# A change to a kernel

A Trainium2 kernel in raw Bass. Each change is traced through the code before it is run; then its result is given, and at the end why.

## The inputs

From the reference program:

~~~python
kernel_name = 'mk_adaln_ffn_d2_seqx_r4_f05c13'
~~~

The reference program's inputs, by name, type and shape:

~~~text
x: float32 [4, 512, 512]
fside_BxSxS_0: float32 [4, 512, 512]
cond_512: float32 [4, 128]
L0_cond_w: float32 [512]
L0_cond_u: float32 [512]
L0_ffn_gate_w: float32 [2048, 512]
L0_ffn_up_w: float32 [2048, 512]
L0_ffn_down_w: float32 [512, 2048]
L1_cond_w: float32 [512]
L1_cond_u: float32 [512]
L1_ffn_router_w: float32 [512, 8]
L1_ffn_Wa: float32 [8, 512, 128]
L1_ffn_Wb: float32 [8, 128, 512]
~~~

## The kernel

This version passes the check below. Parts that the changes do not touch are left out, as marked.

~~~python
import math
from contextlib import ExitStack
import numpy as np
import concourse.bass as bass
from concourse import mybir
FP32 = mybir.dt.float32
FP16 = mybir.dt.float16
FP8R = mybir.dt.float8e5
ALU = mybir.AluOpType
# ... lines 10 to 16 stand in the diff
    steps = [(u, n // 2 if n < 10 and n % 2 == 0 else None) for n, u in enumerate(weight_units(0))]
    return steps + [(("y", i), None) for i in range(4)]
def batch_steps(weights, following):
    steps, n = [], 0
# ... lines 21 to 34 stand in the diff
    KC = C // P
    NT = T // P
    I = gate_w.shape[0]
    NQ = I // 512
    NE, _, RANK = moe_a.shape
    BLK = 32
    NBLK = 512 // BLK
    assert (NT, KC, NQ, RANK) == (4, 4, 4, P)
    FP8_MAX = 448.0
    EPS = 1e-30
    E30 = float(np.exp(np.float32(30.0)))
    DOWN20 = 2.0 ** -20
    LEAST = 1.125 * 2.0 ** -6
    KY, KW, KH, KM = 8, 10, 10, 8
    PRO = first_steps()
    HEAD = batch_steps(True, True)
    MID = batch_steps(False, True)
    LAST = batch_steps(False, False)
    U_HEAD = len(PRO)
    U_MID = U_HEAD + len(HEAD)
    LM = len(MID)
    def units_before(b):
        return U_HEAD if isinstance(b, int) and b == 0 else (b - 1) * LM + U_MID
# ... lines 58 to 66 left out
    with ctx:
# ... lines 68 to 71 left out
        wg = sb("wg", [P, 2, NQ, KC, 512], FP16)
        wu = sb("wu", [P, 2, NQ, KC, 512], FP16)
        wd = sb("wd", [P, 2, NQ, 4, C], FP16)
# ... lines 75 to 79 left out
        ek = sb("ek", [P, 2, T])
# ... lines 81 to 87 left out
        yT = sb("yT", [P, 2, KC, T], FP16)
# ... lines 89 to 117 left out
        wa = parts_of(wg)[:, :, 0:KC * NE * RANK].rearrange("p a (k n) -> p a k n", k=KC)
        wb = parts_of(wu)[:, :, 0:NE * C].rearrange("p a (e n) -> p a e n", e=NE)
        def raw_at(w, part, at):
            return parts_of(w)[:, part, at:at + 2048].bitcast(FP32)
        wa_raw = [raw_at(w, part, 4096) for w in (wg, wu) for part in range(2)]
# ... lines 123 to 146 left out
        ps_gate, ps_up, ps_t, ps_m = bank("ps_gate"), bank("ps_up"), bank("ps_t"), bank("ps_m")
# ... lines 148 to 156 left out
        s_xnat = sem("s_xnat")
# ... lines 158 to 162 left out
        s_th = sem("s_th")
        s_ek = sem("s_ek")
        s_eu = sem("s_eu")
        s_cd = sem("s_cd")
        s_ln = sem("s_ln")
        s_rd = sem("s_rd")
        s_ytr = sem("s_ytr")
        s_ysrc = sem("s_ysrc")
        s_gate = sem("s_gate")
        s_up = sem("s_up")
        s_silu = sem("s_silu")
        s_h = sem("s_h")
# ... lines 175 to 186 left out
        s_lo = sem("s_lo")
# ... lines 188 to 206 left out
        s_e1 = sem("s_e1")
        s_m = sem("s_m")
        s_mhi = sem("s_mhi")
        s_mlo = sem("s_mlo")
        s_e2 = sem("s_e2")
        s_out = sem("s_out")
        s_outd = sem("s_outd")
        NCD = 15
        NRT = 16
        def part_of(unit, k, part):
            if unit[0] == "w":
                _, m, q, r = unit
                return (wg, wu, wd)[m][:, part, q, :, P * r:P * r + P]
            if unit[0] == "y":
# ... lines 221 to 226 stand in the diff
        def _(sp):
            def load_weight(u, unit):
                _, m, q, r = unit
                if u >= 4:
                    sp.wait_ge(s_qp, u - 3)
                rows = w_drams[m][P * (4 * q + r):P * (4 * q + r + 1), :] if m < 2 else \
                    w_drams[m][P * r:P * (r + 1), 512 * q:512 * (q + 1)]
                sp.dma_start(src[:, u % 4, :], rows).then_inc(s_wload[u % 4], 16)
            def load_cond(j, b, source):
                if not (isinstance(j, int) and j == 0):
                    sp.wait_ge(s_ftr, j * KC)
                    sp.wait_ge(s_xtr, j * KC)
                sp.dma_start(f_nat[:, :, :], f_t[b]).then_inc(s_fnat, 16)
                sp.dma_start(x_nat[:, :, :], source[b]).then_inc(s_xnat, 16)
            def load_residual(j, b, source, done, value):
                if done is not None:
                    sp.wait_ge(done, value)
# ... lines 244 to 246 left out
            for n, (w, u) in enumerate(((w0, u0), (w1, u1))):
# ... lines 248 to 252 left out
            units = [unit for unit, _ in PRO + HEAD]
            for u in range(4):
                load_weight(u, units[u])
            load_residual(0, 0, x_t, None, 0)
            for u in range(4, U_MID):
                if u == U_HEAD:
                    load_cond(1, 1, x_t)
                if units[u][0] == "w":
                    load_weight(u, units[u])
# ... lines 262 to 272 left out
            sp.wait_ge(s_up, 16 * NB - 4)
# ... lines 274 to 291 left out
        def _(pool):
# ... lines 293 to 297 left out
            nc.gpsimd.affine_select(out=ident[:, :], in_=ident[:, :], compare_op=ALU.not_equal, fill=1.0,
                                    base=0, pattern=[[-1, P]], channel_multiplier=1).then_inc(s_const, 1)
            nc.gpsimd.affine_select(out=onehot[:, :, :], in_=onehot[:, :, :], compare_op=ALU.not_equal, fill=1.0,
                                    base=0, pattern=[[-1, NE], [0, P]], channel_multiplier=1).then_inc(s_const, 1)
            nc.gpsimd.affine_select(out=lower[:, :, :], in_=lower[:, :, :], compare_op=ALU.is_gt, fill=0.0,
                                    base=0, pattern=[[1, NE], [-1, NE]], channel_multiplier=0).then_inc(s_const, 1)
# ... lines 304 to 307 left out
            def normalise(u, k, unit):
                pool.wait_ge(s_rinv, u + 1)
                if not (isinstance(u, int) and u < 4):
# ... lines 311 to 313 left out
            def dequantise(u, k):
                pool.wait_ge(s_nq, u + 1)
                at = blocks(qp[:, k % 4, :])
                nc.gpsimd.tensor_tensor(at, at, spread(scale[:, k % 4, :]), ALU.mult).then_inc(s_deq, 1)
            def cond_a(j):
                pool.wait_ge(s_eu, j + 1)
                if not isinstance(j, int):
                    nc.gpsimd.tensor_tensor(gap[:, 1:2], nleast[:, 0:1], nleast[:, 0:1], ALU.add)
                nc.gpsimd.tensor_scalar(eu[:, :], eu[:, :], E30, None, ALU.min).then_inc(s_pu, 1)
                pool.wait_ge(s_pu, j * 2 + 1)
                pool.wait_ge(s_cd, j * NCD + 1)
                nc.gpsimd.tensor_tensor(fT[:, :], eu[:, :], fT[:, :], ALU.mult).then_inc(s_pu, 1)
            def run(steps, base, k0, j0):
                for k, (unit, piece) in enumerate(steps):
# ... lines 328 to 335 stand in the diff
                run(MID, units_before(b), U_MID, b * KC + KC)
            uL = units_before(NB - 1)
            run(LAST, uL, U_MID, NB * KC)
            for n in range(16 - HALF, 16):
                dequantise(uL + n, U_MID + n)
            def low(b, e):
                pool.wait_ge(s_mhi, b * NE + (e + 1))
                nc.gpsimd.tensor_tensor(mT[:, e % 2, 1, :], ms[:, e % 2, :], mT[:, e % 2, 0, :], ALU.subtract)\
# ... lines 344 to 352 stand in the diff
            experts(NB - 1, False)
        @block.scalar
        def _(act):
            act.wait_ge(s_csum, 1)
            nc.scalar.activation(tf[:, :], csum[:, :], ACT.Sigmoid).then_inc(s_tf, 1)
            act.wait_ge(s_par, 5 * 16)
            nc.scalar.activation(ew[:, :, :], wv[:, :, :], ACT.Exp).then_inc(s_dw, 1)
            act.wait_ge(s_dw, 1)
            nc.scalar.activation(dw[:, :, :], ew[:, :, :], ACT.Exp, scale=-1.0).then_inc(s_dw, 1)
            def cond_x(j, c):
                act.wait_ge(s_ftr, j + 1)
# ... lines 364 to 369 stand in the diff
                act.wait_ge(s_fT, j + 1)
# ... lines 371 to 376 stand in the diff
                nc.scalar.activation(rd[:, :], rd[:, :], ACT.Exp, scale=-1.0).then_inc(s_rd, 1)
            def piece_of(layer, j0, c):
                if c < KC:
                    cond_x(j0 + c, c)
                if c > 0:
                    cond_ln(j0 + (c - 1), c - 1)
                if c < KC:
                    cond_e(layer, j0 + c, c)
            def high(u, k, unit, g0):
                act.wait_ge(s_tr, u + 1)
                if unit[0] == "h":
                    n = 4 * unit[1] + unit[2]
                    if not (isinstance(g0, int) and g0 + n < 2):
                        act.wait_ge(s_down, g0 + n - 1)
                nc.scalar.activation(part_of(unit, k, 0), ps_t[:, :].rearrange("p (k t) -> p k t", k=4), ACT.Copy,
                                     scale=-(2.0 ** power_of[unit[0]]))\
                    .then_inc(s_hi, 1)
            def carry(u):
                if not isinstance(u, int):
# ... lines 396 to 405 left out
            def own(u, k, unit, g0, y0):
                if unit[0] == "h":
                    n = 4 * unit[1] + unit[2]
                    act.wait_ge(s_gate, g0 + n + 1)
                    if not (isinstance(g0, int) and g0 + n < 2):
                        act.wait_ge(s_h, g0 + n - 1)
                    nc.scalar.activation(silu[:, n % 2, :], ps_gate[:, :], ACT.Silu, scale=2.0 ** -(KY + KW))\
                        .then_inc(s_silu, 1)
                if unit[0] == "y":
                    act.wait_ge(s_ytr, y0 + unit[1] + 1)
                    act.wait_ge(s_qp, u - 3)
                    nc.scalar.activation(src[:, k % 4, :], ps_m[:, :], ACT.Copy).then_inc(s_ysrc, 1)
            def run(steps, base, k0, before, g0, y0, j0, layer=0):
                units = before + [unit for unit, _ in steps]
# ... lines 420 to 434 stand in the diff
            def split_high(dst, raw, landed, part_free=None):
                act.wait_ge(landed, 16)
                nc.scalar.activation(dst, raw, ACT.Copy, scale=2.0 ** KM).then_inc(s_whi, 1)
            run(LAST, uL, U_MID, tail, gL, 4 * NB, 4 * NB, 1)
            high(uL + 13, U_MID + 13, ("h", 3, 1), gL)
            round_constant(uL + 15, U_MID + 15)
            def squares(b):
                act.wait_ge(s_cd, (b + NB + 1) * KC * NCD)
                nc.scalar.activation(sq[:, :, :], y_ch[:, :, :], ACT.Square).then_inc(s_sq, 1)
            def y_high(b):
                nc.scalar.activation(yT[:, 0, :, :], y_ch[:, :, :], ACT.Copy, scale=2.0 ** KM).then_inc(s_yhi, 1)
            def router(b):
                act.wait_ge(s_rt, b * NRT + 1)
# ... lines 448 to 452 left out
            def spread_copy(b, e):
                act.wait_ge(s_cb, b * NE + (e + 1))
                if e >= 2 or not (isinstance(b, int) and b == 0):
                    act.wait_ge(s_m, b * NE + (e - 1))
                nc.scalar.activation(cbs[:, e % 2, :], ps_t[:, :], ACT.Copy).then_inc(s_cbs, 1)
            def expert_high(b, e):
                act.wait_ge(s_m, b * NE + (e + 1))
                if e >= 2 or not (isinstance(b, int) and b == 0):
                    act.wait_ge(s_e2, b * NE + (e - 1))
                nc.scalar.activation(mT[:, e % 2, 0, :], ms[:, e % 2, :], ACT.Copy).then_inc(s_mhi, 1)
            def experts(b, following):
                spread_copy(b, 0)
                for e in range(NE):
                    if e + 1 < NE:
                        spread_copy(b, e + 1)
# ... lines 468 to 473 stand in the diff
                    act.wait_ge(s_e1, b * NE + NE)
                    y_high(b + 1)
                    router(b + 1)
            for k in range(KC):
                split_high(wa[:, 0, k, :], wa_raw[k], s_wa[k])
            high(uL + 14, U_MID + 14, ("h", 3, 2), gL)
            act.wait_ge(s_qp, uL + 16)
            squares(0)
            act.wait_ge(s_up, 16 * NB)
            y_high(0)
            high(uL + 15, U_MID + 15, ("h", 3, 3), gL)
            for k in range(4):
                split_high(wb[:, 0, 2 * k:2 * k + 2, :].rearrange("p e n -> p (e n)"), wb_raw[k], s_wb[k])
# ... lines 487 to 492 left out
        def _(dve):
            v = nc.vector
            n = [0]
            def link(ins):
                n[0] += 1
                ins.then_inc(s_prep, 1)
# ... lines 499 to 507 left out
            for layer in range(2):
                link(v.tensor_tensor(dec[:, layer], dw[:, layer].unsqueeze(2).to_broadcast([P, KC, NB]),
# ... lines 510 to 516 left out
            def cond_a(layer, j, c, b):
                at = j * NCD
                e = ek[:, c % 2, :]
                e_back = ek[:, c % 2, ::-1]
                dd = dec[:, layer, c, bass.ds(b, 1)].to_broadcast([P, T])
                g = gb[:, layer, c, bass.ds(b, 1)]
                k = kb[:, layer, c, bass.ds(b, 1)]
                def did(ins):
                    ins.then_inc(s_cd, 1)
                dve.wait_ge(s_ek, j + 1)
                did(v.scalar_tensor_tensor(out=ekv[:, :], in0=e, scalar=E30, in1=fT[:, :],
                                           op0=ALU.min, op1=ALU.mult))
                did(v.tensor_scalar(e, e, E30, None, ALU.min))
                dve.wait_ge(s_cd, at + 1)
                did(v.tensor_tensor_scan(fwd_n[:, :], dd, ekv[:, :], 0.0, ALU.mult, ALU.add))
                dve.wait_ge(s_cd, at + 2)
                did(v.tensor_tensor_scan(fwd_d[:, :], dd, e, 0.0, ALU.mult, ALU.add))
                dve.wait_ge(s_cd, at + 3)
                did(v.tensor_tensor(ini[:, 0:1], fwd_n[:, T - 1:T], g, ALU.mult))
                dve.wait_ge(s_cd, at + 4)
                did(v.tensor_tensor(ini[:, 1:2], fwd_d[:, T - 1:T], g, ALU.mult))
                dve.wait_ge(s_cd, at + 6)
                did(v.tensor_tensor_scan(e_back, dd, fwd_d[:, ::-1], ini[:, 1:2], ALU.mult, ALU.add))
                did(v.tensor_tensor_scan(ekv[:, ::-1], dd, fwd_n[:, ::-1], ini[:, 0:1], ALU.mult, ALU.add))
                dve.wait_ge(s_pu, j * 2 + 2)
                dve.wait_ge(s_cd, at + 7)
                did(v.scalar_tensor_tensor(out=fwd_d[:, :], in0=e, scalar=k, in1=eu[:, :],
                                           op0=ALU.mult, op1=ALU.add))
                dve.wait_ge(s_cd, at + 9)
# ... lines 546 to 558 stand in the diff
                v.scalar_tensor_tensor(out=fwd_d[:, :], in0=fwd_d[:, :], scalar=2.0, in1=rd[:, :],
                                       op0=ALU.subtract, op1=ALU.mult).then_inc(s_cd, 1)
                dve.wait_ge(s_cd, at + 14)
                if c == 0:
                    y_free()
                v.scalar_tensor_tensor(out=y_ch[:, c, :], in0=num[:, :], scalar=ncb[:, bass.ds(b, 1)],
                                       in1=fwd_d[:, :], op0=ALU.mult, op1=ALU.mult).then_inc(s_cd, 1)
            def piece_of(layer, j0, c, b, y_free):
                if c > 0:
                    cond_b(layer, j0 + (c - 1), c - 1, b, y_free)
                if c < KC:
                    cond_a(layer, j0 + c, c, b)
            def blocks(ap):
                return ap.rearrange("p (n k) -> p n k", k=BLK)
            def low(u, k, unit):
                dve.wait_ge(s_hi, u + 1)
                v.scalar_tensor_tensor(out=part_of(unit, k, 1), in0=ps_t[:, :].rearrange("p (k t) -> p k t", k=4),
                                       scalar=-(2.0 ** power_of[unit[0]]), in1=part_of(unit, k, 0),
                                       op0=ALU.mult, op1=ALU.subtract).then_inc(s_lo, 1)
# ... lines 578 to 587 left out
            def largest(u, k, unit, g0, y0, loads):
                if unit[0] == "h":
                    m = 4 * unit[1] + unit[2]
                    dve.wait_ge(s_silu, g0 + m + 1)
                    dve.wait_ge(s_up, g0 + m + 1)
                    v.scalar_tensor_tensor(out=src[:, k % 4, :], in0=ps_up[:, :], scalar=2.0 ** -(KY + KW),
                                           in1=silu[:, m % 2, :], op0=ALU.mult, op1=ALU.mult).then_inc(s_h, 1)
                    dve.wait_ge(s_h, g0 + m + 1)
                elif unit[0] == "y":
                    dve.wait_ge(s_ysrc, y0 + unit[1] + 1)
                else:
                    loads[k % 4] += 16
                    dve.wait_ge(s_wload[k % 4], loads[k % 4])
                v.tensor_reduce(amax[:, k % 2, :], blocks(src[:, k % 4, :]), AX.X, ALU.max,
                                apply_absolute_value=True).then_inc(s_amax, 1)
            def scales(u, k):
                dve.wait_ge(s_amax, u + 1)
                if not (isinstance(u, int) and u < 4):
# ... lines 606 to 617 left out
            def run(steps, base, k0, before, g0, y0, j0, b, loads, layer=0, y_free=None, sums=None):
                units = before + [unit for unit, _ in steps]
                nb = len(before)
                for k, (unit, piece) in enumerate(steps):
                    n, at = k0 + k, base + k
                    if n >= HALF:
                        round_up(at - HALF, n - HALF)
                    if unit[0] == "h":
                        low(at - BACK, n - BACK, units[nb + k - BACK])
                    else:
                        largest(at, n, unit, g0, y0, loads)
                    if n >= HALF:
                        round_off(at - HALF, n - HALF)
                    if unit[0] == "h":
                        largest(at, n, unit, g0, y0, loads)
                    scales(at, n)
# ... lines 634 to 648 stand in the diff
            uL, gL = units_before(NB - 1), 16 * (NB - 1)
            run(LAST, uL, U_MID, tail, gL, 4 * NB, 4 * NB, 0, loads, layer=1,
                y_free=lambda: dve.wait_ge(s_ytr, 4 * NB), sums=NB - 2)
            def split_low(dst, raw, high_, n):
                dve.wait_ge(s_whi, n)
                v.scalar_tensor_tensor(out=dst, in0=raw, scalar=2.0 ** KM, in1=high_,
                                       op0=ALU.mult, op1=ALU.subtract).then_inc(s_wlo, 1)
            def y_low(b):
                dve.wait_ge(s_yhi, b + 1)
                v.scalar_tensor_tensor(out=yT[:, 1, :, :].rearrange("p k t -> p (k t)"),
                                       in0=y_ch[:, :, :].rearrange("p k t -> p (k t)"), scalar=2.0 ** KM,
                                       in1=yT[:, 0, :, :].rearrange("p k t -> p (k t)"),
                                       op0=ALU.mult, op1=ALU.subtract).then_inc(s_ylo, 1)
            def router(b):
                at = b * NRT
                m = [0]
                def did(ins):
                    m[0] += 1
                    ins.then_inc(s_rt, 1)
                    dve.wait_ge(s_rt, at + m[0])
# ... lines 669 to 671 left out
                did(v.tensor_scalar(ssq[:, :], lgs[:, :, NE], 1e-24, None, ALU.max))
                dve.wait_ge(s_sqrt, b + 1)
                did(v.reciprocal(nr1[:, :], nrm[:, :]))
                did(v.tensor_tensor(nr1[:, :], nr1[:, :], ssq[:, :], ALU.mult))
                did(v.tensor_tensor(nr1[:, :], nr1[:, :], nrm[:, :], ALU.add))
                did(v.reciprocal(nr2[:, :], nr1[:, :]))
                did(v.scalar_tensor_tensor(out=lg[:, :, :], in0=lgs[:, :, 0:NE], scalar=2.0,
                                           in1=nr2[:, :].unsqueeze(2).to_broadcast(over_e),
                                           op0=ALU.mult, op1=ALU.mult))
                did(v.tensor_reduce(mx[:, :], lg[:, :, :], AX.X, ALU.max))
                did(v.tensor_tensor(lg[:, :, :], lg[:, :, :], mx[:, :].unsqueeze(2).to_broadcast(over_e),
                                    ALU.subtract))
                dve.wait_ge(s_exp, b + 1)
                did(v.tensor_reduce(zz[:, :], pe_[:, :, :], AX.X, ALU.add))
                did(v.reciprocal(mx[:, :], zz[:, :]))
                did(v.tensor_tensor(pe_[:, :, :], pe_[:, :, :], mx[:, :].unsqueeze(2).to_broadcast(over_e),
# ... lines 688 to 699 left out
                did(v.tensor_reduce(cnt[:, :, :], gt[:, :, :, :], AX.X, ALU.add))
                did(v.scalar_tensor_tensor(out=cmb[:, :, :], in0=cnt[:, :, :], scalar=1.5, in1=pe_[:, :, :],
                                           op0=ALU.is_lt, op1=ALU.mult))
                did(v.tensor_reduce(zz[:, :], cmb[:, :, :], AX.X, ALU.add))
                did(v.reciprocal(mx[:, :], zz[:, :]))
                did(v.tensor_tensor(cmb[:, :, :], cmb[:, :, :], mx[:, :].unsqueeze(2).to_broadcast(over_e),
                                    ALU.mult))
                assert m[0] == NRT
            ps_e = (ps_gate, ps_up)
            def expert(b, e):
                dve.wait_ge(s_e1, b * NE + (e + 1))
                dve.wait_ge(s_cbs, b * NE + (e + 1))
                if e >= 2 or not (isinstance(b, int) and b == 0):
                    dve.wait_ge(s_mlo, b * NE + (e - 1))
                v.scalar_tensor_tensor(out=ms[:, e % 2, :], in0=ps_e[e % 2][:, :], scalar=2.0 ** -KM,
                                       in1=cbs[:, e % 2, :], op0=ALU.mult, op1=ALU.mult).then_inc(s_m, 1)
            def finish(b):
                dve.wait_ge(s_xres, (b + NB) * 16 + 16)
                dve.wait_ge(s_e2, b * NE + NE)
                for i in range(NT):
                    v.scalar_tensor_tensor(out=x_res[:, i, :], in0=ps_o[i][:, :], scalar=2.0 ** -(2 * KM),
                                           in1=x_res[:, i, :], op0=ALU.mult, op1=ALU.add).then_inc(s_out, 1)
            def y_used(b):
                def wait():
                    dve.wait_ge(s_lgt, b + 1)
                    dve.wait_ge(s_ylo, b + 1)
                    dve.wait_ge(s_sq, b + 1)
                return wait
# ... lines 728 to 735 stand in the diff
                finish(b)
            low(uL + 13, U_MID + 13, ("h", 3, 1))
            for n in (14, 15):
                round_up(uL + n, U_MID + n)
                round_off(uL + n, U_MID + n)
            for k in range(KC):
                split_low(wa[:, 1, k, :], wa_raw[k], wa[:, 0, k, :], k + 1)
            low(uL + 14, U_MID + 14, ("h", 3, 2))
            y_low(0)
            low(uL + 15, U_MID + 15, ("h", 3, 3))
            for k in range(4):
                e2 = slice(2 * k, 2 * k + 2)
                split_low(wb[:, 1, e2, :].rearrange("p e n -> p (e n)"), wb_raw[k],
                          wb[:, 0, e2, :].rearrange("p e n -> p (e n)"), KC + k + 1)
# ... lines 750 to 754 left out
                experts(b, True)
            experts(NB - 1, False)
        @block.tensor
        def _(pe):
            t = nc.tensor
            pe.wait_ge(s_const, 7)
            def split_product(bank_, lhs, rhs, nk, first, last, done=None):
                for k in range(nk):
                    for n, (a, c) in enumerate(((0, 0), (0, 1), (1, 0))):
                        ins = t.matmul(bank_, lhs(a, k), rhs(c, k), start=first and k == 0 and n == 0,
                                       stop=last and k == nk - 1 and n == 2)
                if done is not None:
                    ins.then_inc(done, 1)
            def transpose4(bank_, tiles, done):
# ... lines 769 to 792 stand in the diff
                    pe.wait_ge(s_x1, (b - 1) * NT + (i + 1))
# ... lines 794 to 801 stand in the diff
                    pe.wait_ge(s_lo, u)
                transpose4(ps_t, [qp[:, k % 4, P * n:P * n + P] for n in range(4)], s_tr)
# ... lines 804 to 817 stand in the diff
                            pe.wait_ge(s_cd, (j0 + KC) * NCD)
                            pe.wait_ge(s_th, j0 + KC)
                        else:
                            pe.wait_ge(s_ysrc, y0 + i)
# ... lines 822 to 857 stand in the diff
            ps_e = (ps_gate, ps_up)
            def router(b):
                pe.wait_ge(s_rwl, 16)
                pe.wait_ge(s_sq, b + 1)
                if isinstance(b, int) and b == 0:
                    pe.wait_ge(s_lo, uL + 16)
                else:
                    pe.wait_ge(s_cbs, b * NE)
                for i in range(NT):
                    for k in range(KC):
                        t.matmul(ps_t[:, 16 * i:16 * i + NE], y_ch[:, k, P * i:P * i + P], rw[:, k, :],
                                 start=k == 0, stop=k == KC - 1)
                    for k in range(KC):
                        ins = t.matmul(ps_t[:, 16 * i + NE:16 * i + NE + 2], sq[:, k, P * i:P * i + P], ones[:, :],
                                       start=k == 0, stop=k == KC - 1)
                ins.then_inc(s_lgt, 1)
            def combine(b):
                pe.wait_ge(s_rt, b * NRT + NRT)
                for i in range(NT):
                    ins = t.transpose(ps_t[0:NE, P * i:P * i + P], cmb[:, i, :], ident[:, :])
                ins.then_inc(s_ctr, 1)
# ... lines 879 to 884 left out
            def first(b, e):
                if e < 2 and isinstance(b, int) and b == 0:
                    pe.wait_ge(s_silu if e == 0 else s_h, 16 * NB)
                else:
                    pe.wait_ge(s_m, b * NE + (e - 1))
                split_product(ps_e[e % 2][:, :], lambda a, k: wa[:, a, k, RANK * e:RANK * e + RANK],
                              lambda c, k: yT[:, c, k, :], KC, True, True, s_e1)
            def second(b, e):
                pe.wait_ge(s_mlo, b * NE + (e + 1))
                for i in range(NT):
                    if e == 0:
                        if isinstance(b, int) and b == 0:
                            pe.wait_ge(s_x1, NB * NT)
                        else:
                            pe.wait_ge(s_out, (b - 1) * NT + (i + 1))
                    for n, (a, c) in enumerate(((0, 0), (0, 1), (1, 0))):
                        ins = t.matmul(ps_o[i][:, :], mT[:, e % 2, a, P * i:P * i + P], wb[:, c, e, :],
                                       start=e == 0 and n == 0, stop=e == NE - 1 and n == 2)
                ins.then_inc(s_e2, 1)
            def batch(b, following):
                pe.wait_ge(s_ylo, b + 1)
                first(b, 0)
                combine(b)
                spread(b, 0)
                for e in range(NE):
# ... lines 910 to 917 stand in the diff
            router(0)
            down(uL + 14, 3, 2, NB - 1)
            down(uL + 15, 3, 3, NB - 1)
            pe.wait_ge(s_wlo, 8)
            batch(0, True)
            with pe.Fori(1, NB - 1) as b:
                batch(b, True)
            batch(NB - 1, False)
_INS = ['x', 'fside_BxSxS_0', 'cond_512', 'L0_cond_w', 'L0_cond_u', 'L0_ffn_gate_w', 'L0_ffn_up_w', 'L0_ffn_down_w',
        'L1_cond_w', 'L1_cond_u', 'L1_ffn_router_w', 'L1_ffn_Wa', 'L1_ffn_Wb']
def kernel(**inputs):
    import numpy as _np
    import concourse.bacc as _bacc
# ... lines 931 to 934 left out
    for name in _INS:
        a = _np.ascontiguousarray(inputs[name])
        arrays[f"in_{name}_dram"] = a
        args.append(nc.dram_tensor(f"in_{name}_dram", a.shape, _mybir.dt.from_np(a.dtype), kind="ExternalInput").ap())
    shape = inputs["x"].shape
    args.append(nc.dram_tensor("out_0_dram", shape, _mybir.dt.float32, kind="ExternalOutput").ap())
# ... lines 941 to 943 left out
~~~

## The check

Each version is built for the chip and then run in the instruction-level simulator with its race detector on. The run must end, and the outputs must be finite and agree with the reference within bounds. A version can fail by a data race, a semaphore race, a deadlock, NaN or inf, wrong values, a read of memory that it has not written, or a refusal by the build. The simulator fills memory that was never written with NaN and refuses most reads of bytes that still belong to an earlier tile.

## Change 1, to the kernel above

~~~diff
--- before.py
+++ after.py
@@ -10,7 +10,8 @@
 ACT = mybir.ActivationFunctionType
 AX = mybir.AxisListType
 HALF, BACK = 2, 3
-Y_AT = (7, 3, 2, 1)
+PIECES = {0: 0, 3: 1, 6: 2, 9: 3, 11: 4}
+Y_AT = (7, 5, 3, 1)
 def weight_units(q):
     return [("w", m, q, r) for m in range(3) for r in range(4)]
 def first_steps():
@@ -21,14 +22,20 @@
     for q in range(4):
         more = weight_units(q + 1) if weights and q < 3 else []
         for i in range(4):
-            steps.append((("h", q, i), n // 3 if n % 3 == 0 and n < 15 else None))
+            steps.append((("h", q, i), PIECES.get(n)))
             steps += [(u, None) for u in more[3 * i:3 * i + 3]]
-            if following and q == 3 and i == 0:
-                steps.append((("y", 0), None))
+            if following and q == 3:
+                steps.append((("y", i), None))
             n += 1
-    if following:
-        steps += [(("y", i), None) for i in range(1, 4)]
     return steps
+def products(steps):
+    plan = {k: [] for k in range(len(steps))}
+    at = [k for k, (unit, _) in enumerate(steps) if unit[0] == "h"]
+    nexts = at[1:] + ([len(steps)] if steps[-1][0][0] == "y" else [])
+    for n, k in enumerate(nexts):
+        plan[max(at[n], k - 2) if at else k - 1].append(("gate", n + 1 if at else 16))
+        plan[k - 1].append(("up", n + 1 if at else 16))
+    return plan
 def adaln_ffn(nc, x, f, cond, w0, u0, gate_w, up_w, down_w, w1, u1, router_w, moe_a, moe_b, out):
     NB, T, C = x.shape
     P = 128
@@ -221,6 +228,7 @@
                 return yT[:, part, :, P * unit[1]:P * unit[1] + P]
             n = 4 * unit[1] + unit[2]
             return hT[:, n % 2, part, :, :]
+        tail = [("y", 2), ("h", 3, 3), ("y", 3)]
         power_of = {"w": KW, "y": KY, "h": KH}
         block = ctx.enter_context(nc.Block())
         @block.sync
@@ -328,8 +336,8 @@
                     if k0 + k >= HALF:
                         dequantise(base + (k - HALF), k0 + k - HALF)
                     normalise(base + k, k0 + k, unit)
-                    if piece is not None and piece < KC:
-                        cond_a(j0 + piece)
+                    if k > 0 and steps[k - 1][1] in range(KC):
+                        cond_a(j0 + steps[k - 1][1])
             run(PRO, 0, 0, 0)
             run(HEAD, U_HEAD, U_HEAD, KC)
             with pool.Fori(1, NB - 1) as b:
@@ -344,9 +352,9 @@
                     .then_inc(s_mlo, 1)
             def experts(b, following):
                 for e in range(NE):
-                    if following and e < KC:
-                        cond_a((b + (NB + 1)) * KC + e)
                     low(b, e)
+                    if following and 1 <= e <= KC:
+                        cond_a((b + (NB + 1)) * KC + (e - 1))
             experts(0, True)
             with pool.Fori(1, NB - 1) as b:
                 experts(b, True)
@@ -364,6 +372,7 @@
                 if not (isinstance(j, int) and j == 0):
                     act.wait_ge(s_cd, (j - 1) * NCD + 11)
                 nc.scalar.activation(fT[:, :], ps_m[:, :], ACT.Copy).then_inc(s_fT, 1)
+            def cond_tanh(j, c):
                 act.wait_ge(s_xtr, j + 1)
                 nc.scalar.activation(th[:, c % 2, :], ps_m[:, :], ACT.Tanh, scale=0.5).then_inc(s_th, 1)
             def cond_e(layer, j, c):
@@ -371,6 +380,7 @@
                 nc.scalar.activation(ek[:, c % 2, :], fT[:, :], ACT.Exp).then_inc(s_ek, 1)
                 nc.scalar.activation(eu[:, :], fT[:, :], ACT.Exp, bias=uv[:, layer, c:c + 1]).then_inc(s_eu, 1)
             def cond_ln(j, c):
+                nc.scalar.preload_act_table_set("natural_log_exp_and_others")
                 act.wait_ge(s_cd, j * NCD + 10)
                 nc.scalar.activation(rd[:, :], ek[:, c % 2, :], ACT.Ln).then_inc(s_ln, 1)
                 act.wait_ge(s_ln, j + 1)
@@ -420,15 +430,16 @@
                 nb = len(before)
                 for k, (unit, piece) in enumerate(steps):
                     if k0 + k >= BACK:
-                        high(base + (k - BACK), k0 + k - BACK, units[nb + k - BACK], g0)
+                        high(base + (k - BACK), k0 + k - BACK, units[nb + k - BACK], g0 if k >= BACK else g0 - 16)
                     if k0 + k >= 1:
                         round_constant(base + (k - 1), k0 + k - 1)
                     own(base + k, k0 + k, unit, g0, y0)
+                    if k > 0 and steps[k - 1][1] in range(KC):
+                        cond_tanh(j0 + steps[k - 1][1], steps[k - 1][1])
                     if piece is not None:
                         piece_of(layer, j0, piece)
-            tail = [("y", 1), ("y", 2), ("y", 3)]
             run(PRO, 0, 0, [], 0, 0, 0)
-            run(HEAD, U_HEAD, U_HEAD, tail, 0, 4, 4)
+            run(HEAD, U_HEAD, U_HEAD, [("y", 1), ("y", 2), ("y", 3)], 0, 4, 4)
             with act.Fori(1, NB - 1) as b:
                 run(MID, units_before(b), U_MID, tail, b * 16, b * 4 + 4, b * 4 + 4)
             uL, gL = units_before(NB - 1), 16 * (NB - 1)
@@ -468,6 +479,8 @@
                     if following and e == NE - 1:
                         squares(b + 1)
                     expert_high(b, e)
+                    if following and 1 <= e <= KC:
+                        cond_tanh((b + (NB + 1)) * KC + (e - 1), e - 1)
                     if following and e <= KC:
                         piece_of(1, (b + (NB + 1)) * KC, e)
                 if following:
@@ -546,13 +559,15 @@
                 did(v.tensor_scalar(e, fwd_d[:, :], 1e-8, None, ALU.max))
                 did(v.scalar_tensor_tensor(out=num[:, :], in0=ekv[:, :], scalar=k, in1=fT[:, :],
                                            op0=ALU.mult, op1=ALU.add))
+            def cond_b(layer, j, c, b, y_free):
+                at = j * NCD
+                e = ek[:, c % 2, :]
+                def did(ins):
+                    ins.then_inc(s_cd, 1)
                 dve.wait_ge(s_th, j + 1)
                 dve.wait_ge(s_cd, at + 11)
                 did(v.scalar_tensor_tensor(out=num[:, :], in0=th[:, c % 2, :], scalar=1.0, in1=num[:, :],
                                            op0=ALU.add, op1=ALU.mult))
-            def cond_b(layer, j, c, b, y_free):
-                at = j * NCD
-                e = ek[:, c % 2, :]
                 dve.wait_ge(s_rd, j + 1)
                 v.tensor_tensor(fwd_d[:, :], e, rd[:, :], ALU.mult).then_inc(s_cd, 1)
                 dve.wait_ge(s_cd, at + 13)
@@ -634,15 +649,14 @@
                     if unit[0] != "h" and n >= BACK:
                         low(at - BACK, n - BACK, units[nb + k - BACK])
                     inverses(at, n)
-                    if sums is not None and k == 1:
+                    if sums is not None and k == 2:
                         for i in range(NT):
                             sum_x1(sums, i)
-                    if piece is not None:
-                        piece_of(layer, j0, piece, b, y_free)
-            tail = [("y", 1), ("y", 2), ("y", 3)]
+                    if k > 0 and steps[k - 1][1] is not None:
+                        piece_of(layer, j0, steps[k - 1][1], b, y_free)
             loads = [0] * 4
             run(PRO, 0, 0, [], 0, 0, 0, 0, loads, y_free=lambda: None)
-            run(HEAD, U_HEAD, U_HEAD, tail, 0, 4, 4, 1, loads, y_free=lambda: dve.wait_ge(s_ytr, 4))
+            run(HEAD, U_HEAD, U_HEAD, [("y", 1), ("y", 2), ("y", 3)], 0, 4, 4, 1, loads, y_free=lambda: dve.wait_ge(s_ytr, 4))
             with dve.Fori(1, NB - 1) as b:
                 run(MID, units_before(b), U_MID, tail, b * 16, b * 4 + 4, b * 4 + 4, b + 1, loads,
                     y_free=lambda: dve.wait_ge(s_ytr, b * 4 + 4), sums=b - 1)
@@ -728,8 +742,8 @@
             def experts(b, following):
                 for e in range(NE):
                     expert(b, e)
-                    if following and e <= KC:
-                        piece_of(1, (b + (NB + 1)) * KC, e, b + 1, y_used(b))
+                    if following and 1 <= e <= KC + 1:
+                        piece_of(1, (b + (NB + 1)) * KC, e - 1, b + 1, y_used(b))
                 if following:
                     y_low(b + 1)
                     router(b + 1)
@@ -769,24 +783,23 @@
                 for i, tile in enumerate(tiles):
                     ins = t.transpose(bank_[:, P * i:P * i + P], tile, ident[:, :])
                 ins.then_inc(done, 1)
-            def cond_a(j, c, bank_free):
+            def cond_f(j, c, bank_free):
                 if c == 0:
                     pe.wait_ge(s_fnat, (j // KC) * 16 + 16 if isinstance(j, int) else j * 4 + 16)
-                    pe.wait_ge(s_xnat, (j // KC) * 16 + 16 if isinstance(j, int) else j * 4 + 16)
                 bank_free(j)
                 transpose4(ps_m, [f_nat[:, i, P * c:P * c + P] for i in range(NT)], s_ftr)
+            def cond_x(j, c):
+                if c == 0:
+                    pe.wait_ge(s_xnat, ((j // KC) * 16 + 16) if isinstance(j, int) else j * 4 + 16)
                 pe.wait_ge(s_fT, j + 1)
                 transpose4(ps_m, [x_nat[:, i, P * c:P * c + P] for i in range(NT)], s_xtr)
-            def gate_up(g, q, i):
-                lhs = lambda a, k: yT[:, a, k, P * i:P * i + P]
+            def product(what, g, n):
+                q, i = n // 4 % 4, n % 4
+                w, bank_, read, done = (wg, ps_gate, s_silu, s_gate) if what == "gate" else (wu, ps_up, s_h, s_up)
                 if not (isinstance(g, int) and g == 0):
-                    pe.wait_ge(s_silu, g)
-                split_product(ps_gate[:, :], lhs, lambda c, k: wg[:, c, q, k, :], KC, True, True,
-                              s_gate)
-                if not (isinstance(g, int) and g == 0):
-                    pe.wait_ge(s_h, g)
-                split_product(ps_up[:, :], lhs, lambda c, k: wu[:, c, q, k, :], KC, True, True,
-                              s_up)
+                    pe.wait_ge(read, g)
+                split_product(bank_[:, :], lambda a, k: yT[:, a, k, P * i:P * i + P],
+                              lambda c, k: w[:, c, q, k, :], KC, True, True, done)
             def down(u, q, i, b):
                 pe.wait_ge(s_lo, u + 1)
                 if q == 0 and not (isinstance(b, int) and b == 0):
@@ -794,8 +807,6 @@
                 n = (4 * q + i) % 2
                 split_product(ps_o[i][:, :], lambda a, k: hT[:, n, a, k, :], lambda c, k: wd[:, c, q, k, :],
                               4, q == 0, q == NQ - 1, s_down)
-            def ready_y(base, i):
-                return base - Y_AT[i] + 1
             def parts(u, k):
                 pe.wait_ge(s_deq, u + 1)
                 if not (isinstance(u, int) and u == 0):
@@ -804,14 +815,8 @@
             def run(steps, base, k0, before, g0, y0, j0, b, ready):
                 units = before + [unit for unit, _ in steps]
                 nb = len(before)
+                plan = products(steps)
                 for k, (unit, piece) in enumerate(steps):
-                    if unit[0] == "h":
-                        _, q, i = unit
-                        if b is not None and isinstance(b, int) and b == 0:
-                            pe.wait_ge(s_lo, ready[unit])
-                        elif q == 0:
-                            pe.wait_ge(s_lo, ready_y(base, i))
-                        gate_up(g0 + (4 * q + i), q, i)
                     if unit[0] == "y":
                         i = unit[1]
                         if i == 0:
@@ -822,36 +827,41 @@
                         transpose4(ps_m, [y_ch[:, c, P * i:P * i + P] for c in range(KC)], s_ytr)
                     if k0 + k >= HALF:
                         parts(base + (k - HALF), k0 + k - HALF)
-                    if k0 + k >= BACK:
-                        past = units[nb + k - BACK]
-                        if past[0] == "h":
-                            down(base + (k - BACK), past[1], past[2], b)
+                    for what, n in plan[k]:
+                        if what == "gate":
+                            if n in ready:
+                                pe.wait_ge(s_lo, base + ready[n])
+                            product(what, g0 + n, n)
                     if piece is not None and piece < KC:
                         def free(j, c=piece):
                             if c > 0:
                                 pe.wait_ge(s_th, j)
                             elif not (isinstance(y0, int) and y0 == 0):
                                 pe.wait_ge(s_ysrc, y0)
-                        cond_a(j0 + piece, piece, free)
-            order = {unit: n for n, (unit, _) in enumerate(PRO + HEAD) if unit[0] == "w"}
-            ready = {}
-            for unit, _ in HEAD:
-                if unit[0] == "h":
-                    _, q, i = unit
-                    need = max(order[("w", m, q, r)] for m in range(2) for r in range(4)) + 1
-                    ready[unit] = max(need, ready_y(U_HEAD, i) if i else U_HEAD - 3)
-            order_d = {q: max(order[("w", 2, q, r)] for r in range(4)) + 1 for q in range(NQ)}
-            for n, (unit, _) in enumerate(HEAD):
-                if unit[0] == "h":
-                    assert order_d[unit[1]] <= U_HEAD + n + 1
-                    assert ready[unit] <= U_HEAD + n - (BACK - 1)
-            tail = [("y", 1), ("y", 2), ("y", 3)]
-            run(PRO, 0, 0, [], 0, 0, 0, 0, None)
-            run(HEAD, U_HEAD, U_HEAD, tail, 0, 4, 4, 0, ready)
+                        cond_f(j0 + piece, piece, free)
+                    if k > 0 and steps[k - 1][1] in range(KC):
+                        cond_x(j0 + steps[k - 1][1], steps[k - 1][1])
+                    if k0 + k >= BACK:
+                        past = units[nb + k - BACK]
+                        if past[0] == "h":
+                            down(base + (k - BACK), past[1], past[2], b if k >= BACK else b - 1)
+                    for what, n in plan[k]:
+                        if what == "up":
+                            product(what, g0 + n, n)
+            places = {unit: n for n, (unit, _) in enumerate(HEAD)}
+            ready_pro = {16: U_HEAD - 3}
+            ready_head = {i: i - 3 for i in range(1, 4)}
+            for q in range(1, NQ):
+                ready_head[4 * q] = max(places["w", m, q, r] for m in range(2) for r in range(4)) + 1
+            ready_head[16] = len(HEAD) - Y_AT[0] + 1
+            ready_mid = {i: 1 - Y_AT[i] for i in range(1, 4)}
+            ready_mid[16] = LM - Y_AT[0] + 1
+            run(PRO, 0, 0, [], -16, 0, 0, 0, ready_pro)
+            run(HEAD, U_HEAD, U_HEAD, [("y", 1), ("y", 2), ("y", 3)], 0, 4, 4, 0, ready_head)
             with pe.Fori(1, NB - 1) as b:
-                run(MID, units_before(b), U_MID, tail, b * 16, b * 4 + 4, b * 4 + 4, b, None)
+                run(MID, units_before(b), U_MID, tail, b * 16, b * 4 + 4, b * 4 + 4, b, ready_mid)
             uL, gL = units_before(NB - 1), 16 * (NB - 1)
-            run(LAST, uL, U_MID, tail, gL, 4 * NB, 4 * NB, NB - 1, None)
+            run(LAST, uL, U_MID, tail, gL, 4 * NB, 4 * NB, NB - 1, ready_mid)
             parts(uL + 14, U_MID + 14)
             down(uL + 13, 3, 1, NB - 1)
             parts(uL + 15, U_MID + 15)
@@ -910,8 +920,10 @@
                     if e + 1 < NE:
                         first(b, e + 1)
                         spread(b, e + 1)
+                    if following and 1 <= e <= KC:
+                        cond_x((b + (NB + 1)) * KC + (e - 1), e - 1)
                     if following and e < KC:
-                        cond_a((b + (NB + 1)) * KC + e, e, lambda j: pe.wait_ge(s_th, j))
+                        cond_f((b + (NB + 1)) * KC + e, e, lambda j: pe.wait_ge(s_th, j))
                     if following and e == NE - 1:
                         router(b + 1)
                     second(b, e)
~~~

### Trace

**Step 1. Hunks in order.**
- `PIECES`, `Y_AT=(7,5,3,1)`, `batch_steps`: a following batch's y units alternate with the h units of q=3.
- `products`: plans gate/up products ahead of their h unit.
- `tail` becomes `y2, h33, y3`.
- Pool: `cond_a` runs one step after its piece; in the experts it runs after `low`, at e=1..4.
- ACT: `cond_tanh` is split off (`th`, `s_th`, ps_m); `cond_ln` gains `preload_act_table_set`; `high` takes `g0 - 16` for k<3.
- DVE: op 12 (`num`, `s_th`) moves to `cond_b`; `sums` moves to k==2; pieces run one step later.
- PE: `cond_f`/`cond_x` are split; `product` replaces `gate_up`; `ready` tables are new; `down` for k<3 gets b-1.

**Step 2. Layout of MID.** h units 0..11 stand at 0..11, then h30=12, y0=13, h31=14, y1=15, h32=16, y2=17, h33=18, y3=19. LM stays 20, a multiple of 4, so `src[k % 4]` keeps its phase. `LM - Y_AT` is 13, 15, 17, 19, which matches. The last three units are `y2, h33, y3`, which match `tail`. HEAD ends the same way, and PRO ends in y0..y3, which matches HEAD's `before`.

**Step 3. Product counts.** PRO has no h, so `plan[len-1]` holds gate and up 16 with g0=-16: g=0, q=0, i=0, no wait. HEAD and each MID issue n=1..16. LAST ends in h, so it issues 1..15. The total is 1+16(NB-1)+15 = 16NB, which agrees with `wait_ge(s_up, 16 * NB)`. In MID, gate/up n+1 stand at step n for n<12; then gate 13 at 12 and up 13 at 13; gate 14 at 14 and up 14 at 15; gate 15 at 16 and up 15 at 17; gate 16 at 18 and up 16 at 19.

**Step 4. Are the yT tiles written before they are read?** PRO: y0 is unit U_HEAD-4, and the wait is `s_lo >= U_HEAD-3`. HEAD i=1: base-2 covers y1 at base-3; i=3: base covers y3. MID i=1: base-4 covers y1 at base-5; i=2: base-2 covers y2 at base-3; i=3: base covers y3 at base-1. Product 16 waits for base+14, which covers y0 at 13. HEAD weights of the next q: the wu units end at place 10 of a group, the low comes at step 13, and gate 4q stands at step 14 with its `ready_head[4 * q]` wait; up follows. The wd units end at place 15, and the first down reading them waits for a later unit's low.

**Step 5. Is a tile overwritten too soon?** yT tile 0 is last read by products 12, at step 11; y0 is transposed by `parts` at step 15 and `high` waits for `s_tr`. Tile 1: up 13 at 13, parts at 17. Tile 2: up 14 at 15, parts at 19. Tile 3: up 15 at 17, parts at next step 1. Matmuls complete in program order on TensorE, as the Trainium skill's tensor engine page states, so `s_tr` covers those reads.

**Step 6. hT across the batch edge.** h33 is cast at ACT step 1 of the next batch, with `g0 - 16`, n=15: `s_down >= g0-2`, which covers unit 13, the earlier holder of slot 1. With plain g0 this would have asked for future downs; `g0 if k >= BACK else g0 - 16` closes it. `down` of h33 is at PE step 1. q is 3 there, so b-1 selects nothing.

**Step 7. ps_o.** DVE `sum_x1` at k==2 needs the down of PE step 1, which needs the low of DVE step 1: available. The next batch's h00 down is at PE step 3, and waits for `s_x1`. The inside of `sum_x1` is left out.

**Step 8. The bank ps_m.** `cond_f` writes, ACT copies with `s_fT`, `cond_x` waits `s_fT, j + 1`, and tanh gives `s_th`. The next `cond_f` waits `s_th, j`, or `s_ysrc, y0` for c=0. Pieces are at least two steps apart (9 and 11 the nearest), so `cond_x` of c precedes `cond_f` of c+1. y0 waits `s_th, j0 + KC`. In the experts, PE issues `cond_x(e-1)` before `cond_f(e)`. Each pair of ACT and PE accesses is ordered.

**Step 9. Counts of s_cd.** `cond_a` gives 1..11 and `cond_b` 12..15. DVE runs b(c-1), then a(c), so the order remains a, b, a, b. `cond_ln` waits +10, when `e` is clamped. Does `th[c % 2]` get overwritten, since `cond_tanh` has no s_cd wait? ACT's preceding `cond_x(j)` waited `(j-1)*NCD+11`, beyond op 12 of j-2; that closes the reuse. `num` is consumed by b before the next a. `rd` is rewritten only after j*15+10, past the previous op 14. `fT` and `eu` keep their wait of +11.

**Step 10. Cycle inside a MID step?** PE step k: parts(k-2) needs DVE low(k-3) and round_off(k-2). Low needs ACT high(k-3), which needs parts(k-3) at PE step k-1. Gate n+1 needs ACT own(k), whose gate n is older. Up n+1 needs DVE largest(k), whose up n is older. At a y step, DVE's largest comes before low, and needs `s_ysrc`; PE does the y transposes before parts, so that closes. At k=2, gate 3 needs low(base-1), which is in DVE step 2 before largest. At PRO's last step, gate 16 needs low of y0 in the same DVE step, after largest(y3), whose transposes PE has already issued.

**Step 11. Cycle through the pieces?** ACT piece c at step p waits for DVE cond_a(c-1), at p'+1 < p. DVE cond_b(c-1) at p+1 needs `s_rd` from ACT step p. Pool cond_a at p+1 needs `s_eu` from ACT step p and the first DVE op of p+1; DVE has already given `inverses` for Pool's normalise. y0 at 13 needs cond_b(3) at DVE step 12. No cycle.

**Step 12. Experts.** In iteration e, ACT does expert_high(e), tanh(e-1), then piece e; its `cond_x(e)` wait needs DVE cond_a(e-1), in DVE iteration e, which needs Pool cond_a(e-1), after `low(e)`, which needs only expert_high(e). PE reaches cond_f(e) after `s_th` of e-1, before ACT's piece. DVE uses e=1..5 of 8, and `squares(b+1)` comes at e=7. It closes.

**Step 13. Final and sync parts.** `s_up >= 16NB-4` still means q=0..2 are read, as gate n precedes up n on PE. `wa_raw` at 4096 is q=2. `x_nat` reloads wait for `s_xtr`.

**Step 14. Table preload.** `preload_act_table_set` names the set with both exp and ln, which the Trainium skill's ScalarE page lists. The call is not printed elsewhere, and the skill does not describe it; Ln and Exp both follow it directly on ACT. Nothing printed contradicts it.

**Step 15. Weighing.** No fault follows from the printed lines. The riskiest new access is the early gate 16 on yT tile 0 while h units of the old batch are still pending; `ready_mid[16] = LM - Y_AT[0] + 1`, with parts(y0) after product 12, closes it. A pass is forecast; the residual risk lies in the preload call and the left-out helpers.

Verdict before the run: it passes the check (chance of passing: 80 in 100).

### Result

The version passed the check.

## Why change 1 passed

A near version deadlocked:

~~~text
DeadlockException: Deadlock detected!
simulate(): machine quiescent with 16 timeline(s) still parked — deadlock:
  Core 0: ACT waits for PE, PE waits for ACT.
  The program has branches, so an instruction said to be still to come may never run.
  Core 0: ACT is stuck at I-2461 (Activation, kernel.py:377): s_xtr (Sem115) is 20 and must be >= 21. PE I-8861 (Matmult, kernel.py:784) would add 1, but comes 8 instructions after I-8852, where PE is stuck; 7 more instructions would add to it.
  Core 0: PE is stuck at I-8852 (Matmult, kernel.py:784): s_th (Sem117) is 20 and must be >= 21. ACT I-2461 (Activation, kernel.py:377) would add 1, but ACT is stuck at it; 7 more instructions would add to it.
[cut]
~~~

From that version to this one:

~~~diff
--- before.py
+++ after.py
@@ -921,8 +921,8 @@
                         first(b, e + 1)
                         spread(b, e + 1)
+                    if following and 1 <= e <= KC:
+                        cond_x((b + (NB + 1)) * KC + (e - 1), e - 1)
                     if following and e < KC:
                         cond_f((b + (NB + 1)) * KC + e, e, lambda j: pe.wait_ge(s_th, j))
-                    if following and 1 <= e <= KC:
-                        cond_x((b + (NB + 1)) * KC + (e - 1), e - 1)
                     if following and e == NE - 1:
                         router(b + 1)
~~~

The easiest place to break is the PE order in `batch`, where a piece comes on each consecutive `e`. `cond_f(j)` waits `s_th` >= j. That value comes from ACT's `cond_tanh` of piece j-1, which first waits `act.wait_ge(s_xtr, j + 1)` for its own j, that is, for `cond_x` of piece j-1. This version issues `cond_x((b + (NB + 1)) * KC + (e - 1), e - 1)` before `cond_f`, so the increment precedes the wait that depends on it.

The near version had the two swapped. Its message shows the cycle at piece 21: PE is stuck at `s_th` 20, needing 21 (`cond_f(21)`), while ACT is stuck at `s_xtr` 20, needing 21 (`cond_tanh(20)`). The PE instruction that would add 1 comes 8 instructions after the one where PE is stuck. `cond_f(20)` at `e` = 0 had passed, needing only 20.

In `run` the printed order is `cond_f` then `cond_x`, which is safe there because pieces stand at least two steps apart: `cond_x` of the previous piece comes one step after it, before the next `cond_f`. The deciding rule, that a wait must not precede on its own queue the instruction its release depends on, comes from the code and the message.

The trace in hindsight. The forecast was right. Step 8 decided it ("PE issues `cond_x(e-1)` before `cond_f(e)`"), and step 12 followed the same chain through ACT, DVE and Pool. Step 14 rested on a guess about `preload_act_table_set`; the pass settles that the build and simulator accept it, and nothing about its effect on a chip. Step 7 leaned on the left-out inside of `sum_x1`, and step 13 on the left-out `parts_of` and reload lines; the simulator run raised no fault there. Steps 3 to 6 recount correctly: 1 + 16(NB-1) + 15 = 16NB products, and `g0 - 16` gives a wait of g0-2.

To carry over. When a two-part handshake through one PSUM bank is split across loop trips, check on the waiting queue that the second half of piece j-1 is issued before the first half of piece j, separately for each loop, since a gap between pieces can protect one loop and not the other.
